# A change to a kernel

A Trainium2 kernel in raw Bass. Each change is traced through the code before it is run; then its result is given, and at the end why.

## The inputs

From the reference program:

~~~python
kernel_name = 'mk_flamingo_gated_d2_seqx_r8_daa9d4'
~~~

The reference program's inputs, by name, type and shape:

~~~text
x: float32 [16, 64, 256]
ctx_2048: float32 [16, 64, 256]
g_xattn: float32 [2]
g_ffn: float32 [2]
L0_xattn_ln_w: float32 [256]
L0_xattn_ln_b: float32 [256]
L0_xattn_wq: float32 [2048, 256]
L0_xattn_wq_scale: float32 []
L0_xattn_q_in_scale: float32 [256]
L0_xattn_wqx: float32 [2048, 256]
L0_xattn_wqx_scale: float32 []
L0_xattn_qx_in_scale: float32 [256]
L0_xattn_wk: float32 [1024, 256]
L0_xattn_wk_scale: float32 []
L0_xattn_k_in_scale: float32 [256]
L0_xattn_wv: float32 [1024, 256]
L0_xattn_wv_scale: float32 []
L0_xattn_v_in_scale: float32 [256]
L0_xattn_w_kv_x: float32 [2048, 256]
L0_xattn_qln_w: float32 [128]
L0_xattn_qln_b: float32 [128]
L0_xattn_kln_w: float32 [128]
L0_xattn_kln_b: float32 [128]
L0_xattn_qxln_w: float32 [128]
L0_xattn_qxln_b: float32 [128]
L0_xattn_kxln_w: float32 [128]
L0_xattn_kxln_b: float32 [128]
L0_xattn_wproj: float32 [256, 4096]
L0_xattn_proj_w_scale: float32 []
L0_xattn_proj_in_scale: float32 []
L0_xattn_proj_smooth: float32 [4096]
L0_ffn_router_w: float32 [32, 256]
L0_ffn_w_gate: float32 [32, 256, 96]
L0_ffn_w_up: float32 [32, 256, 96]
L0_ffn_w_down: float32 [32, 96, 256]
L1_xattn_gamma: float32 []
L1_ffn_gate_W_packed: int32 [2048, 128]
L1_ffn_gate_scales: float32 [2048, 8]
L1_ffn_up_W_packed: int32 [2048, 128]
L1_ffn_up_scales: float32 [2048, 8]
L1_ffn_down_W_packed: int32 [256, 1024]
L1_ffn_down_scales: float32 [256, 64]
~~~

## The kernel

This version passes the check below. Parts that the changes do not touch are left out, as marked.

~~~python
from contextlib import ExitStack
import numpy as np
import concourse.bass as bass
from concourse import mybir
ALU = mybir.AluOpType
ACT = mybir.ActivationFunctionType
AX = mybir.AxisListType
F32 = mybir.dt.float32
F32R = mybir.dt.float32r
BF16 = mybir.dt.bfloat16
U16 = mybir.dt.uint16
FP8 = mybir.dt.float8e4
I32 = mybir.dt.int32
P = 128
BATCH, SEQ, HID = 16, 64, 256
TOKENS = BATCH * SEQ
TILES = TOKENS // P
# ... lines 18 to 30 left out
def keep_busy(nc, k, bank, count):
    for _ in range(count):
        nc.tensor.matmul(k.ps[:, bank, :].rearrange("p (r n) -> p r n", r=4), k.ident[:],
                         k.ident[:].unsqueeze(1).broadcast_to([P, 4, P]), start=True, stop=True)
# ... lines 35 to 43 left out
def row_rstd(nc, pool, mv, rstd, half_neg, stats_in, s0, chain, c0, halves=(0, 1), twice=False):
    for f in halves:
        cols = slice(4 * f, 4 * f + 4)
        pool.wait_ge(stats_in, s0 + 8 * f + 8)
        nc.gpsimd.tensor_scalar(rstd[:, cols], mv[:, cols, 1], *((1.0 + EPS, EPS * EPS) if twice else (1.0, EPS)), ALU.mult, ALU.add
# ... lines 49 to 57 left out
def round_to_fp8(nc, chain, y, e, out):
# ... lines 59 to 61 left out
    chain(nc.vector.tensor_tensor(y, y, e, ALU.add))
    chain(nc.vector.tensor_tensor(out, y, e, ALU.subtract))
def gated_attention(nc, k, a):
    x, ident, vec, ps = k.x, k.ident, k.vec, k.ps
    with ExitStack() as st:
# ... lines 67 to 105 left out
        acc = sb("acc", [P, TILES, HID], F32)
        out_scale = sb("out_scale", [P, 1], F32)
        names = ("x_in0", "x_in1", "c_in", "v_in", "ident_in", "stats_done", "row_std_done", "row_normed", "c_high",
# ... lines 109 to 113 left out
                 "out_ready", "out_added", "acc_zeroed", "fin_step", "acc_scaled", "last_ready")
# ... lines 115 to 122 left out
        def is_unit(u):
            return 0 <= u < UNITS
        def cat_bank(u, r):
            return PROJ + 2 if (u, r) == (LAST, 0) else CAT_BANK
        def out_bank(u):
            return PROJ if u == LAST - 1 else CAT_BANK
# ... lines 129 to 151 left out
        def _(pe):
# ... lines 153 to 206 left out
            def values(u, r):
                pe.wait_ge(s["pt_copied"], 2 * u + r + 1)
                if r == 0:
                    pe.wait_ge(s["v_copied"], 4 * u + 4)
                    if 0 < u < LAST:
                        pe.wait_ge(s["out_added"], 2 * u)
                elif u < LAST:
# ... lines 214 to 224 left out
            def outputs(u):
                pe.wait_ge(s["catq_ready"], 2 * u + 2)
                pe.wait_ge(s["wp_lo_done"], u // 2 + 1)
                for j in range(2):
                    for q in range(2):
                        t = 2 * j + q
                        steps = [(f, w) for f in range(2 * HPG) for w in (wp_hi, wp_lo)]
                        for n, (f, w) in enumerate(steps):
                            last = mm(ps[:, out_bank(u) + j, q * HID:q * HID + HID],
                                      catq[:, f // HPG, f % HPG, t * P:t * P + P], w[:, f, :],
                                      start=(n == 0), stop=(n == len(steps) - 1))
                    last.then_inc(s["out_ready"], 1)
# ... lines 237 to 261 left out
            def step(h):
                here = is_unit(h)
# ... lines 264 to 266 left out
                if is_unit(h - 2):
                    turn_probs(h - 2, 1)
                if is_unit(h - 1):
# ... lines 270 to 272 left out
                if is_unit(h - 2):
                    values(h - 2, 1)
                if is_unit(h - 1):
# ... lines 276 to 280 left out
                if is_unit(h - 1):
                    turn_probs(h - 1, 0)
                if is_unit(h - 2):
# ... lines 284 to 287 left out
                if is_unit(h - 1):
# ... lines 289 to 302 left out
        def _(act):
# ... lines 304 to 309 left out
            def output_weights_high(g):
                act.wait_ge(s["wp_in"], 16 * g + 16)
                if g > 0:
                    act.wait_ge(s["out_ready"], 4 * g)
# ... lines 314 to 363 left out
            def step(h):
                g, here = h // 2, is_unit(h)
# ... lines 366 to 370 left out
                if is_unit(h - 2):
# ... lines 372 to 374 left out
                if is_unit(h - 1):
                    exponent(h - 1, 0)
                if is_unit(h - 2):
# ... lines 378 to 391 left out
                if is_unit(h - 1):
# ... lines 393 to 401 left out
                if is_unit(h - 1):
# ... lines 403 to 417 left out
                                         ).then_inc(s["affine_done"], 1)
                if q >= 2:
                    act.wait_ge(s["quantised"], q - 1)
                for c in range(CH):
                    act.wait_ge(s["affine_done"], CH * q + c + 1)
                    for t in range(4):
                        nc.scalar.activation(scaled16[:, q % 2, c, t, :], lnT[:, c * 256:c * 256 + 256], ACT.Copy,
                                             scale=r_in[:, CH * t + c:CH * t + c + 1]).then_inc(s["scaled"], 1)
            def tail():
                exponent(LAST, 0)
                probs_out(LAST - 1, 1)
                take(LAST - 1, 1)
                exponent(LAST, 1)
                probs_out(LAST, 0)
                take(LAST, 0)
                probs_out(LAST, 1)
                take(LAST, 1)
            scale_rows(0)
            for c in range(CH):
                weights_high(0, c)
            scale_rows(1)
            scale_rows(2)
            for h in range(UNITS):
                step(h)
            tail()
        @block.gpsimd
        def _(pool):
            nc.gpsimd.memset(k.eps[:], EPS)
            nc.gpsimd.memset(k.half_neg[:], -0.5).then_inc(s["row_std_done"], 1)
            pool.wait_ge(s["row_std_done"], 1)
            row_rstd(nc, pool, mv, row_std, k.half_neg, s["stats_done"], 0, s["row_std_done"], 1, twice=True)
            nc.gpsimd.memset(acc[:], 0.0).then_inc(s["acc_zeroed"], 1)
            def rstd_of(h, i):
                n = 4 * h + i
                pool.wait_ge(s["sq_done"], n + 1)
                if n >= 2:
                    pool.wait_ge(s["normed"], n - 1)
                nc.gpsimd.tensor_tensor(rstd[:, i % 2, :], sumsq[:, i % 2, :], k.eps[:, 0:6], ALU.add
                                        ).then_inc(s["rstd_step"], 1)
                pool.wait_ge(s["rstd_step"], n + 1)
                nc.gpsimd.tensor_tensor(rstd[:, i % 2, :], rstd[:, i % 2, :], k.half_neg[:, 0:6], ALU.pow
                                        ).then_inc(s["rstd_ready"], 1)
            def normalise_probs(u, r):
                pool.wait_ge(s["rtotal_done"], 2 * u + r + 1)
                nc.gpsimd.tensor_tensor(probs[:, r], probs[:, r], total[:, r, :].unsqueeze(2).broadcast_to([P, 8, SEQ]),
                                        ALU.mult).then_inc(s["probs_ready"], 1)
            def step(h):
                g, here = h // 2, is_unit(h)
                if here:
                    rstd_of(h, 0)
                    rstd_of(h, 1)
                if is_unit(h - 1):
                    normalise_probs(h - 1, 0)
                if here:
                    rstd_of(h, 2)
                    rstd_of(h, 3)
                if is_unit(h - 1):
                    normalise_probs(h - 1, 1)
            def tail():
                g = GROUPS - 1
                pool.wait_ge(s["wp_hi_done"], g + 1)
                for f in range(2 * HPG):
                    last = nc.gpsimd.tensor_tensor(wp_lo[:, f, :], wp_in[:, f, :], wp_hi[:, f, :].bitcast(F32), ALU.subtract)
                last.then_inc(s["wp_lo_done"], 1)
                normalise_probs(LAST, 0)
                normalise_probs(LAST, 1)
            for h in range(UNITS):
                step(h)
            tail()
        @block.vector
        def _(dve):
            def quantise_rows(j):
                n = [0]
                def chain(ins):
                    n[0] += 1
                    if n[0] == 5:
                        ins.then_inc(s["quantised"], 1)
                    else:
                        ins.then_inc(s["x_round"], 1)
                        dve.wait_ge(s["x_round"], 4 * j + n[0])
                dve.wait_ge(s["scaled"], 8 * j + 8)
                if j > 0:
                    dve.wait_ge(s["quantised"], j)
                round_to_fp8(nc, chain, scaled16[:, j % 2], power16[:], xq[:, :, :, j * 256:j * 256 + 256].rearrange("p k c n -> p c k n"))
            def sum_weights(g, c):
                if c == 0:
                    dve.wait_ge(s["w_in"], 16 * g + 16)
                nc.vector.tensor_reduce(w_mean[:, c, :], w_in[:, c, 0:CENTRED * P].rearrange("p (b d) -> p b d", b=CENTRED),
                                        AX.X, ALU.add).then_inc(s["wt_summed"], 1)
            def centre_weights(g, c):
                dve.wait_ge(s["wt_summed"], CH * g + c + 1)
                rows = w_in[:, c, 0:CENTRED * P].rearrange("p (b d) -> p b d", b=CENTRED)
                nc.vector.scalar_tensor_tensor(rows, w_mean[:, c, :].unsqueeze(2).broadcast_to([P, CENTRED, HD]), -1.0 / HD, rows,
                                               ALU.mult, ALU.add).then_inc(s["wt_centred"], 1)
            def weights_low(g, c):
                dve.wait_ge(s["wt_hi_done"], CH * g + c + 1)
                for cols, kind in W_BLOCKS:
                    low, high = wt_lo[:, g % 2, c, cols], wt_hi[:, g % 2, c, cols].bitcast(F32)
# ... lines 516 to 536 left out
            def queries(h, i):
                t = 4 * (h % 2) + i
                dve.wait_ge(s["tq_ready"], 4 * h + i + 1)
                for r in range(2):
                    last = nc.vector.tensor_scalar(qT[:, r, 2 * t:2 * t + 2].rearrange("p b h s -> p h b s"),
                                                   ps[:, PROJ + 2 * (i % 2), 256 * r:256 * r + 256].rearrange("p (h b s) -> p h b s", h=HPG, b=2),
                                                   vec[:, V_HLN + 2 * r:V_HLN + 2 * r + 1],
                                                   vec[:, V_HLN + 2 * r + 1:V_HLN + 2 * r + 2], ALU.mult, ALU.add)
# ... lines 545 to 554 left out
            def totals(u, r):
                dve.wait_ge(s["exp_done"], 2 * u + r + 1)
                nc.vector.tensor_reduce(total[:, r, :], probs[:, r], AX.X, ALU.add).then_inc(s["total_done"], 1)
                dve.wait_ge(s["total_done"], 2 * u + r + 1)
                nc.vector.reciprocal(total[:, r, :], total[:, r, :]).then_inc(s["rtotal_done"], 1)
            def quantise(u, r):
                dve.wait_ge(s[f"cat_taken{r}"], 2 * u + 2)
                if 0 < u < LAST:
                    dve.wait_ge(s["out_ready"], 2 * u)
# ... lines 564 to 572 left out
            def add_outputs(u, j):
                dve.wait_ge(s["out_ready"], 2 * u + j + 1)
                at = 4 * (u % 2) + 2 * j
                rows = acc[:, at:at + 2, :].rearrange("p t o -> p (t o)")
                nc.vector.tensor_tensor(rows, rows, ps[:, out_bank(u) + j, :], ALU.add).then_inc(s["out_added"], 1)
            def add_to_rows(first, count):
                rows = x[:, first:first + count, :].rearrange("p t o -> p (t o)")
                nc.vector.scalar_tensor_tensor(rows, acc[:, first:first + count, :].rearrange("p t o -> p (t o)"), out_scale[:, 0:1],
                                               rows, ALU.mult, ALU.add).then_inc(s["acc_scaled"], 1)
            def tail():
                half = TILES // 2
                totals(LAST - 1, 1)
                nc.vector.tensor_scalar(out_scale[:], vec[:, S_PW:S_PW + 1], vec[:, S_PI:S_PI + 1], k.gain[:, 0:1],
                                        ALU.mult, ALU.mult).then_inc(s["fin_step"], 1)
                shift(LAST, 0)
                dve.wait_ge(s["fin_step"], 1)
                dve.wait_ge(s["out_added"], 2 * (LAST - 1))
                add_to_rows(half, half)
                totals(LAST, 0)
                shift(LAST, 1)
                quantise(LAST - 1, 0)
                totals(LAST, 1)
                quantise(LAST - 1, 1)
                quantise(LAST, 0)
                quantise(LAST, 1)
                for j in range(2):
                    add_outputs(LAST - 1, j)
                dve.wait_ge(s["out_added"], 2 * LAST)
                add_to_rows(0, half)
                dve.wait_ge(s["acc_scaled"], 2)
                for t in range(half):
                    dve.wait_ge(s["last_ready"], t + 1)
                    nc.vector.scalar_tensor_tensor(x[:, half + t, :], ps[:, LAST_BANKS[t], 0:HID], out_scale[:, 0:1], x[:, half + t, :],
                                                   ALU.mult, ALU.add)
            def step(h):
                g, here = h // 2, is_unit(h)
                ahead = g + 1 < GROUPS
                if here:
                    normalise(h, 0)
                if is_unit(h - 1):
                    shift(h - 1, 0)
                if here:
                    normalise(h, 1)
                    queries(h, 0)
                if is_unit(h - 1):
                    totals(h - 1, 0)
                if h == 0:
                    quantise_rows(2)
                if ahead and h % 2 == 0:
                    sum_weights(g + 1, 0)
                    sum_weights(g + 1, 1)
                    centre_weights(g + 1, 0)
                if ahead and h % 2 == 1:
                    weights_low(g + 1, 0)
                if is_unit(h - 2):
                    quantise(h - 2, 1)
                if is_unit(h - 1):
                    shift(h - 1, 1)
                if here:
                    normalise(h, 2)
                if is_unit(h - 2):
                    add_outputs(h - 2, 0)
                if here:
                    normalise(h, 3)
                if is_unit(h - 2):
                    add_outputs(h - 2, 1)
                if here:
                    queries(h, 2)
                if ahead and h % 2 == 1:
                    weights_low(g + 1, 1)
                if ahead and h % 2 == 0:
                    centre_weights(g + 1, 1)
                if h % 2 == 1 and h < LAST:
                    output_weights_low(g)
                if is_unit(h - 1) and h < LAST:
                    totals(h - 1, 1)
                if h == 0:
                    quantise_rows(3)
                if is_unit(h - 1) and h < LAST:
                    quantise(h - 1, 0)
            row_stats(nc, dve, x, stats, mv, s["stats_done"], 0, ready=lambda n: (s[f"x_in{n // 4}"], 16))
            dve.wait_ge(s["v_in"], 16)
            nc.vector.reciprocal(r_in[:], vec[:, V_IN:V_IN + 8]).then_inc(s["params_ready"], 1)
            nc.vector.reciprocal(r_smooth[:], vec[:, V_SMOOTH:V_SMOOTH + 2 * HEADS].rearrange("p (a h) -> p a h", a=2)
                                 ).then_inc(s["params_ready"], 1)
            for t in range(4):
                nc.vector.tensor_scalar(w_scale[:, CH * t:CH * t + CH], vec[:, V_IN + CH * t:V_IN + CH * t + CH],
                                        vec[:, S_WQ + t:S_WQ + t + 1], None, ALU.mult).then_inc(s["params_ready"], 1)
            row_scale(nc, dve, x, h_rows, mv, row_std, s["row_std_done"], 1, s["row_normed"])
            for c in range(CH):
                sum_weights(0, c)
                centre_weights(0, c)
            quantise_rows(0)
            for c in range(CH):
                weights_low(0, c)
            for c in range(CH):
                dve.wait_ge(s["c_high"], c + 1)
                nc.vector.tensor_tensor(ctx_lo[:, c, :], ctx_in[:, c, :], ctx_hi[:, c, :].bitcast(F32), ALU.subtract
                                        ).then_inc(s["c_low"], 1)
            quantise_rows(1)
            dve.wait_ge(s["acc_zeroed"], 1)
            for h in range(UNITS):
                step(h)
            tail()
class TurnedNorm:
    def __init__(self, nc, k, st, name, interleaved):
        sb = lambda n, shape, dt: st.enter_context(nc.sbuf_tensor(name + n, shape, dt))
        sem = lambda n: st.enter_context(nc.semaphore(name + n))
        self.nc, self.k, self.interleaved = nc, k, interleaved
        self.h = sb("h", [P, TILES, HID], F32)
        self.stats = sb("stats", [P, TILES, 6], F32)
        self.mv = sb("mv", [P, TILES, 2], F32)
        self.rstd = sb("rstd", [P, TILES], F32)
# ... lines 686 to 701 left out
    def tensor(self, pe):
        nc, k = self.nc, self.k
        for j in range(2 * CH):
            half, c = divmod(j, CH)
            if self.interleaved and j == CH:
                keep_busy(nc, k, 7, 2)
# ... lines 708 to 721 left out
C_GROUP = P // C_ROWS
class Context:
    def __init__(self, nc, k, a, st):
        sb = lambda n, shape, dt: st.enter_context(nc.sbuf_tensor("context_" + n, shape, dt))
        self.nc, self.k, self.a = nc, k, a
        self.rows = sb("rows", [P, TILES, HID], F32)
        self.split = sb("split", [P, BATCH, HID], F32R)
# ... lines 729 to 747 left out
    def scalar(self, act, par):
        act.wait_ge(self.rows_in, 16)
        split_high(self.nc.scalar.copy, self.split, self.rows, 0, TILES, self.high, (par,))
# ... lines 751 to 755 left out
    def vector(self, dve, par):
        dve.wait_ge(self.high, par + 1)
        split_low(self.nc, self.split, self.rows, 0, TILES, None, (par,))
# ... lines 759 to 775 left out
def split_high(copy, split, rows, first, last, done, pars=(0, 1)):
    for par in pars:
        dst = split[0:64].rearrange("p (n b) f -> p n b f", b=2)[:, first:last, par]
        copy(dst, rows[64 * par:64 * par + 64, first:last]).then_inc(done, 1)
def split_low(nc, split, rows, first, last, done, pars=(0, 1)):
    for par in pars:
        pairs = split[:].rearrange("p (n b) f -> p n b f", b=2)[:, first:last, par]
        low = nc.vector.tensor_tensor(pairs[64:128], rows[64 * par:64 * par + 64, first:last], pairs[0:64].bitcast(F32), ALU.subtract)
        if done is not None:
            low.then_inc(done, 1)
class Router:
# ... lines 787 to 836 left out
    def vector_choose(self, dve):
# ... lines 838 to 849 left out
        chain(nc.vector.tensor_reduce(col[:], probs[:], AX.X, ALU.add))
# ... lines 851 to 862 left out
        chain(nc.vector.tensor_reduce(col[:], top[:], AX.X, ALU.add))
# ... lines 864 to 870 left out
class FourBitWeights:
    WALL = 6 * 2 * P
    def __init__(self, nc, k, a, st):
# ... lines 874 to 884 left out
        self.s = {n: st.enter_context(nc.semaphore("ffn_" + n))
                  for n in ("w_in0", "w_in1", "unpack", "w_ready", "w_hi_done", "w_lo_done")}
# ... lines 887 to 892 left out
    def unpack(self, dve, j, b, step, free):
        nc, s, base = self.nc, self.s, 4 * (2 * j + b)
        if step == 0:
            self.arrived(dve, j, b)
            if free:
                dve.wait_ge(s["w_lo_done"], 2 * j + b - 1)
            c = self.codes[:, b].bitcast(U16).rearrange("p a (n w) -> p a n w", w=2)[:, :, :, 0]
            nc.vector.scalar_tensor_tensor(self.spread[:], c, 4, c, ALU.logical_shift_left, ALU.bitwise_or).then_inc(s["unpack"], 1)
        elif step == 1:
            dve.wait_ge(s["unpack"], base + 1)
            nc.vector.tensor_scalar(self.mag[:], self.spread[:], 2, 0x1C1C, ALU.logical_shift_left, ALU.bitwise_and).then_inc(s["unpack"], 1)
        elif step == 2:
            dve.wait_ge(s["unpack"], base + 1)
            nc.vector.tensor_scalar(self.sign[:], self.spread[:], 4, 0x8080, ALU.logical_shift_left, ALU.bitwise_and).then_inc(s["unpack"], 1)
        elif step == 3:
            dve.wait_ge(s["unpack"], base + 3)
            nc.vector.tensor_tensor(self.values[:], self.mag[:], self.sign[:], ALU.bitwise_or).then_inc(s["unpack"], 1)
            dve.wait_ge(s["unpack"], base + 4)
        else:
            nibble = step - 4
            last = nc.vector.scalar_tensor_tensor(
                self.w_all[:, b, :].rearrange("p (a c n) -> p a c n", a=3, c=2)[:, :, nibble, :],
                self.values[:].bitcast(FP8).rearrange("p a (n c) -> p a c n", c=2)[:, :, nibble, :], 64.0,
                self.w_scales[:, b], ALU.mult, ALU.mult)
            if nibble == 1:
                last.then_inc(s["w_ready"], 1)
# ... lines 919 to 939 left out
    def gpsimd_high(self, pool, pieces):
        if 0 in pieces:
            pool.wait_ge(self.s["w_ready"], 1)
        for n in pieces:
            cols = slice(n * LOW_PIECE, n * LOW_PIECE + LOW_PIECE)
            last = self.nc.gpsimd.tensor_copy(self.w_hi[:, 0, cols], self.w_all[:, 0, cols])
        if self.WALL // LOW_PIECE - 1 in pieces:
            last.then_inc(self.s["w_hi_done"], 1)
    def gpsimd_low(self, pool, pieces):
        pool.wait_ge(self.s["w_hi_done"], 1)
        for n in pieces:
            cols = slice(n * LOW_PIECE, n * LOW_PIECE + LOW_PIECE)
            last = self.nc.gpsimd.tensor_tensor(self.w_lo[:, 0, cols], self.w_all[:, 0, cols], self.w_hi[:, 0, cols].bitcast(F32),
                                                ALU.subtract)
        if self.WALL // LOW_PIECE - 1 in pieces:
            last.then_inc(self.s["w_lo_done"], 1)
    def gpsimd_ahead(self, pool):
        self.turn.gpsimd(pool, halves=(0,))
def gated_mlp(nc, k, a, name, moe, gain):
# ... lines 959 to 962 left out
    ps, x, ident = k.ps, k.x, k.ident
    func = ACT.Silu if moe else ACT.Gelu_apprx_tanh
    G_BANK, U_BANK, R_BANK, OUT = 0, 1, 2, 4
    with ExitStack() as st:
# ... lines 967 to 973 left out
        else:
            w_all, w_hi, w_lo = k.ffn.w_all, k.ffn.w_hi, k.ffn.w_lo
# ... lines 976 to 981 left out
        turn = TurnedNorm(nc, k, st, name, interleaved=False) if moe else k.ffn.turn
# ... lines 983 to 985 left out
        s.update({n: sem(n) for n in ("w_in0", "w_in1", "w_hi_done", "w_lo_done")} if moe else k.ffn.s)
# ... lines 987 to 989 left out
        def _(sp):
            def load(j, b, free):
# ... lines 992 to 998 left out
                else:
                    k.ffn.load(sp, j, b)
# ... lines 1001 to 1035 left out
        def _(pe):
            mm = nc.tensor.matmul
            keep_busy(nc, k, G_BANK, 5 if moe else 2)
# ... lines 1039 to 1074 left out
            def steps(j, first):
                for b in range(2):
                    for blk in range(NBLK):
                        for half in range(2):
# ... lines 1079 to 1082 left out
                            elif not first:
# ... lines 1084 to 1101 left out
        def _(act):
# ... lines 1103 to 1122 left out
            def steps(j, first):
                for b in range(2):
                    for blk in range(NBLK):
                        for half in range(2):
# ... lines 1127 to 1129 left out
                            elif not first:
# ... lines 1131 to 1162 left out
        def _(dve):
# ... lines 1164 to 1179 left out
            def steps(j, first):
                for b in range(2):
                    for blk in range(NBLK):
                        for half in range(2):
# ... lines 1184 to 1187 left out
                            if not moe and not (isinstance(j, int) and j == STEPS // 2 - 1) and n % (2 * NBLK) > 0:
                                for step in range(2 * (n % (2 * NBLK)) - 2, 2 * (n % (2 * NBLK))):
                                    k.ffn.unpack(dve, j + 1, b, step, True)
# ... lines 1191 to 1197 left out
            else:
                k.ffn.vector_last_stats(dve)
# ... lines 1200 to 1205 left out
            for q in range(TILES // 2):
                dve.wait_ge(s["turned"], q + 1)
                rows = x[:, 2 * q:2 * q + 2, :].rearrange("p t o -> p (t o)")
                nc.vector.scalar_tensor_tensor(rows, ps[:, q, :], k.gain[:, gain:gain + 1], rows, ALU.mult, ALU.add
# ... lines 1210 to 1227 left out
def channel_attention(nc, k, a):
    x, ident, vec, ps = k.x, k.ident, k.vec, k.ps
    k.late_stack = ExitStack()
    k.ffn = FourBitWeights(nc, k, a, k.late_stack)
    with ExitStack() as st:
# ... lines 1233 to 1238 left out
        split = sb("split", [P, BATCH, HID], F32R)
        c_split, cT = k.context.split, k.context.turned
# ... lines 1241 to 1247 left out
        part = sb("part", [P, HID], F32)
        s = {n: sem(n) for n in ("stats_done", "rstd_step", "row_normed", "h_high", "rest_high", "h_low", "rest_low",
                                 "a_ready", "a_taken", "b_ready", "b_taken", "pv_done", "values_set",
                                 "out_taken", "inverted", "scaled", "turned_back", "weighed")}
        A_BANK, B_BANK, OUT_BANK = 0, 4, 7
        PAIRS = C_HEADS // 2
        FIRST_TILES = 2
        block = st.enter_context(nc.Block())
        def a_use(b, what):
            return (PAIRS + 1) * b + what
        TURN = PAIRS
        b_use = {}
        for b, group in ((0, 0), (0, 1), (1, 0), (1, 1)):
            b_use["rows", b, group] = len(b_use)
        for b in range(BATCH):
            for kind, what in (("rows", 0), ("head", 0), ("head", 1), ("head", 2), ("head", 3), ("head", 4), ("head", 5),
                               ("rows", 1), ("head", 6), ("head", 7)):
                if kind == "head":
                    b_use[kind, b, what] = len(b_use)
                elif b + 2 < BATCH:
                    b_use[kind, b + 2, what] = len(b_use)
        def cut(head):
            group, j = divmod(head, C_GROUP)
            return group, slice(C_ROWS * j, C_ROWS * j + C_ROWS)
        def scale_rows(engine, b, t):
            to, rows = slice(64 * (b % 2), 64 * (b % 2) + 64), slice(64 * t, 64 * t + 64)
            dst = weighed[to, :].rearrange("p (b r t d) -> p t b r d", r=2, t=2, d=C_DIM)[:, t]
            src = turned[rows, b % 2].rearrange("p (b h r d) -> p h b r d", h=2, r=2, d=C_DIM)[:, 0]
            return engine.tensor_tensor(dst, src, inv[rows, b % 2].unsqueeze(3).broadcast_to([64, HID // 32, 2, C_DIM]), ALU.mult)
        @block.sync
        def _(sp):
            k.ffn.load(sp, 0, 0)
            k.ffn.load(sp, 0, 1)
        @block.tensor
        def _(pe):
            mm = nc.tensor.matmul
            def replicate(b, group):
                n = b_use["rows", b, group]
                if n >= 3:
                    pe.wait_ge(s["b_taken"], n - 2)
                if 2 <= b < 2 * FIRST_TILES and group == 0:
                    pe.wait_ge(s["h_low"], b // 2 * 2 + 2)
                elif b >= 2 * FIRST_TILES and group == 0:
                    pe.wait_ge(s["rest_low"], 2)
                for which, src in enumerate((split, c_split)):
                    last = mm(ps[:, B_BANK + n % 3, which * HID:which * HID + HID], spread[:, 2 * group + which, :], src[:, b, :],
                              start=True, stop=True)
                last.then_inc(s["b_ready"], 1)
            def row_scores(b, pair):
                n = a_use(b, pair)
                if pair % 2 == 0:
                    pe.wait_ge(s["b_taken"], b_use["rows", b, pair // 2] + 1)
                if n >= 2:
                    pe.wait_ge(s["a_taken"], n - 1)
                for qt in range(CH):
                    for e in range(2):
                        group, rows = cut(2 * pair + e)
                        last = mm(ps[:, A_BANK + 2 * (n % 2) + e, qt * HID:qt * HID + HID], qk_rows[rows, b % 3, group, 0, qt * P:qt * P + P],
                                  qk_rows[rows, b % 3, group, 1, :], start=True, stop=True)
                last.then_inc(s["a_ready"], 1)
            def turn_maxima(b):
                n = a_use(b, TURN)
                pe.wait_ge(s["a_taken"], n)
                for qt in range(CH):
                    last = nc.tensor.transpose(ps[:, A_BANK + 2 * (n % 2), qt * P:qt * P + P], mx[:, qt, :], ident[:])
                last.then_inc(s["a_ready"], 1)
            def column_scores(b, pair):
                n = b_use["head", b, 2 * pair]
                if pair == 0:
                    pe.wait_ge(s["a_taken"], a_use(b, TURN) + 1)
                for e in range(2):
                    pe.wait_ge(s["b_taken"], n + e - 2)
                    group, rows = cut(2 * pair + e)
                    mm(ps[:, B_BANK + (n + e) % 3, :].rearrange("p (c n) -> p c n", c=CH), minus[rows, group, :],
                       mT[rows, b % 2, :].unsqueeze(1).broadcast_to([C_ROWS, CH, HID]), start=True, stop=False)
                for c in range(CH):
                    for e in range(2):
                        group, rows = cut(2 * pair + e)
                        last = mm(ps[:, B_BANK + (n + e) % 3, c * HID:c * HID + HID], qk_rows[rows, b % 3, group, 1, c * P:c * P + P],
                                  qk_rows[rows, b % 3, group, 0, :], start=False, stop=(c == CH - 1))
                        if c == CH - 1:
                            last.then_inc(s["b_ready"], 1)
            def spare(count):
                for _ in range(count):
                    mm(ps[:, OUT_BANK, HID:2 * HID], spread[:, 0, :], c_split[:, 0, :], start=False, stop=False, skip_group_check=True)
            def weigh(b, turn):
                pe.wait_ge(s["b_taken"], b_use["head", b, 4 * turn + 3] + 1)
                if turn == 0:
                    pe.wait_ge(s["values_set"], b + 1)
                    if b > 0:
                        pe.wait_ge(s["out_taken"], b)
                for c in range(CH):
                    for quarter in range(4):
                        t, e = divmod(quarter, 2)
                        last = mm(ps[32 * quarter:32 * quarter + 32, OUT_BANK, 0:HID], vmask[:, b % 2, c, 2 * turn + t + 4 * e, :],
                                  probs[:, 4 * turn + quarter, c * HID:c * HID + HID],
                                  start=(turn == 0 and c == 0), stop=(turn == 1 and c == CH - 1))
                last.then_inc(s["pv_done"], 1)
            keep_busy(nc, k, OUT_BANK, 5)
            pe.wait_ge(s["h_low"], 2)
            replicate(0, 0)
            replicate(0, 1)
            row_scores(0, 0)
            replicate(1, 0)
            row_scores(0, 1)
            replicate(1, 1)
            for pair in range(2, PAIRS):
                row_scores(0, pair)
                keep_busy(nc, k, OUT_BANK, 1)
            turn_maxima(0)
            row_scores(1, 0)
            for b in range(BATCH):
                if b + 2 < BATCH:
                    replicate(b + 2, 0)
                if b + 1 < BATCH:
                    row_scores(b + 1, 1)
                column_scores(b, 0)
                if b > 0:
                    weigh(b - 1, 1)
                else:
                    spare(4)
                if b + 1 < BATCH:
                    row_scores(b + 1, 2)
                if b == 0:
                    spare(4)
                column_scores(b, 1)
                if b == 0:
                    spare(4)
                if b + 1 < BATCH:
                    row_scores(b + 1, 3)
                column_scores(b, 2)
                if b + 2 < BATCH:
                    replicate(b + 2, 1)
                weigh(b, 0)
                if b == 0:
                    spare(10)
                column_scores(b, 3)
                if b + 1 < BATCH:
                    turn_maxima(b + 1)
                if b + 2 < BATCH:
                    row_scores(b + 2, 0)
            weigh(BATCH - 1, 1)
        @block.scalar
        def _(act):
            def take_rows(b, group):
                n = b_use["rows", b, group]
                act.wait_ge(s["b_ready"], n + 1)
                nc.scalar.copy(qk_rows[:, b % 3, group].rearrange("p w n -> p (w n)"), ps[:, B_BANK + n % 3, :]).then_inc(s["b_taken"], 1)
            def exponent(b, head):
                n = b_use["head", b, head]
                act.wait_ge(s["b_ready"], n + 1)
                if b > 0 and head % 4 == 0:
                    act.wait_ge(s["pv_done"], 2 * (b - 1) + head // 4 + 1)
                nc.scalar.activation(probs[:, head, :], ps[:, B_BANK + n % 3, :], ACT.Exp, scale=float(C_DIM) ** -0.5
                                     ).then_inc(s["b_taken"], 1)
            for t in range(FIRST_TILES):
                act.wait_ge(s["row_normed"], t + 1)
                split_high(nc.scalar.copy, split, h, t, t + 1, s["h_high"])
            for b in range(2):
                for group in range(2):
                    take_rows(b, group)
            for b in range(BATCH):
                if b + 2 < BATCH:
                    take_rows(b + 2, 0)
                for head in range(6):
                    exponent(b, head)
                if b + 2 < BATCH:
                    take_rows(b + 2, 1)
                for head in range(6, C_HEADS):
                    exponent(b, head)
            k.ffn.scalar_ahead(act)
        @block.gpsimd
        def _(pool):
            def values(b):
                if b >= 2:
                    pool.wait_ge(s["pv_done"], 2 * (b - 1))
                flat = vmask[:, b % 2].rearrange("p c h m -> p c (h m)")
                for head in range(C_HEADS):
                    col = head * C_ROWS + head // 2 % 2 * C_DIM
                    src = cT[:, :, 64 * b + head * C_DIM:64 * b + head * C_DIM + C_DIM]
                    last = nc.gpsimd.tensor_copy(flat[:, :, col:col + C_DIM], src)
                last.then_inc(s["values_set"], 1)
            def scale_values(b):
                pool.wait_ge(s["inverted"], b + 1)
                pool.wait_ge(s["values_set"], min(b + 3, BATCH))
                if b >= 2:
                    pool.wait_ge(s["turned_back"], b // 2)
                for t in range(2):
                    scale_rows(nc.gpsimd, b, t).then_inc(s["scaled"], 1)
                    pool.wait_ge(s["scaled"], 2 * b + t + 1)
            def add_values(i):
                pool.wait_ge(s["turned_back"], i + 1)
                nc.gpsimd.tensor_tensor(x[:, i, :], x[:, i, :], part[:], ALU.add).then_inc(s["weighed"], 1)
                pool.wait_ge(s["weighed"], i + 1)
            row_rstd(nc, pool, mv, rstd, k.half_neg, s["stats_done"], 0, s["rstd_step"], 0)
            pool.wait_ge(k.context.values_scaled, 1)
            values(0)
            values(1)
            pool.wait_ge(s["row_normed"], TILES)
            for par in range(2):
                pool.wait_ge(*((s["values_set"], 2) if par == 0 else (s["rest_high"], 1)))
                dst = split[0:64].rearrange("p (n b) f -> p n b f", b=2)[:, FIRST_TILES:TILES, par]
                nc.gpsimd.tensor_copy(dst, h[64 * par:64 * par + 64, FIRST_TILES:TILES]).then_inc(s["rest_high"], 1)
            pool.wait_ge(s["rest_high"], 2)
            for b in range(2, BATCH):
                values(b)
                if b > 2 and b % 2 == 0:
                    add_values(b // 2 - 2)
                scale_values(b - 2)
                if 7 <= b <= 8:
                    k.ffn.gpsimd_high(pool, range(2 * (b - 7), 2 * (b - 7) + 2))
                if 9 <= b <= 10:
                    k.ffn.gpsimd_low(pool, range(2 * (b - 9), 2 * (b - 9) + 2))
            add_values(TILES - 2)
            scale_values(BATCH - 2)
            k.ffn.gpsimd_ahead(pool)
        @block.vector
        def _(dve):
            def maxima(b, pair):
                n = a_use(b, pair)
                dve.wait_ge(s["a_ready"], n + 1)
                group, j = divmod(2 * pair, C_GROUP)
                dst = mx[:].rearrange("p q (j r) -> p j q r", j=C_GROUP)[:, j:j + 2, :, group]
                bank = A_BANK + 2 * (n % 2)
                nc.vector.tensor_reduce(dst, ps[:, bank:bank + 2, :].rearrange("p e (q l) -> p e q l", q=CH), AX.X, ALU.max
                                        ).then_inc(s["a_taken"], 1)
            def take_maxima(b):
                n = a_use(b, TURN)
                dve.wait_ge(s["a_ready"], n + 1)
                nc.vector.tensor_copy(mT[:, b % 2], ps[:, A_BANK + 2 * (n % 2), 0:HID]).then_inc(s["a_taken"], 1)
            def turn_values(b):
                dve.wait_ge(s["pv_done"], 2 * (b + 1))
                if b >= 2:
                    dve.wait_ge(s["scaled"], 2 * (b - 1))
                nc.vector.transpose(turned[:, b % 2], ps[:, OUT_BANK, 0:HID]).then_inc(s["out_taken"], 1)
            def invert(b):
                dve.wait_ge(s["out_taken"], b + 1)
                nc.vector.reciprocal(inv[:, b % 2], turned[:, b % 2].rearrange("p (b r) -> p b r", r=32)[:, :, 2 * C_DIM:2 * C_DIM + 2]
                                     ).then_inc(s["inverted"], 1)
            def last_scale(b):
                dve.wait_ge(s["inverted"], b + 1)
                for t in range(2):
                    scale_rows(nc.vector, b, t).then_inc(s["scaled"], 1)
            def turn_back(i):
                dve.wait_ge(s["scaled"], 4 * i + 4)
                if i > 0:
                    dve.wait_ge(s["weighed"], i)
                nc.vector.transpose(part[:], weighed[:]).then_inc(s["turned_back"], 1)
            def last_add(i):
                dve.wait_ge(s["turned_back"], i + 1)
                nc.vector.tensor_tensor(x[:, i, :], x[:, i, :], part[:], ALU.add).then_inc(s["weighed"], 1)
            row_stats(nc, dve, x, stats, mv, s["stats_done"], 0)
            row_scale(nc, dve, x, h, mv, rstd, s["rstd_step"], 0, s["row_normed"])
            for t in range(FIRST_TILES):
                dve.wait_ge(s["h_high"], 2 * t + 2)
                split_low(nc, split, h, t, t + 1, s["h_low"])
            for pair in range(PAIRS):
                maxima(0, pair)
            take_maxima(0)
            maxima(1, 0)
            for b in range(BATCH):
                if b == 1:
                    dve.wait_ge(s["rest_high"], 2)
                    split_low(nc, split, h, FIRST_TILES, TILES, s["rest_low"])
                if b + 1 < BATCH:
                    maxima(b + 1, 1)
                if b > 2 and b % 2 == 1:
                    turn_back((b - 3) // 2)
                if b + 1 < BATCH:
                    maxima(b + 1, 2)
                if b == BATCH - 1:
                    k.ffn.vector_stats_ahead(dve, s["weighed"])
                if b > 0:
                    turn_values(b - 1)
                if b + 1 < BATCH:
                    maxima(b + 1, 3)
                if b > 0:
                    invert(b - 1)
                if 1 <= b <= 12:
                    k.ffn.unpack(dve, 0, (b - 1) // 6, (b - 1) % 6, False)
                if b + 1 < BATCH:
                    take_maxima(b + 1)
                if b + 2 < BATCH:
                    maxima(b + 2, 0)
            k.ffn.vector_ahead(dve, s["weighed"])
            turn_values(BATCH - 1)
            invert(BATCH - 1)
            last_scale(BATCH - 1)
            turn_back(TILES - 1)
            last_add(TILES - 1)
def build(nc, a, out, stages):
    k = Core()
    k.out = out
    with ExitStack() as ctx:
        sb = lambda name, shape, dt: ctx.enter_context(nc.sbuf_tensor(name, shape, dt))
        k.x = sb("x_rows", [P, TILES, HID], F32)
        k.ident = sb("ident", [P, P], F32)
        k.vec = sb("vec", [P, N_VEC], F32)
        k.gain = sb("gain", [P, 4], F32)
        k.eps = sb("eps", [P, 8], F32)
        k.half_neg = sb("half_neg", [P, 8], F32)
        k.ps = ctx.enter_context(nc.psum_tensor("ps", [P, 8, 512], F32))
        for stage in stages:
            stage(nc, k, a)
def pack_vectors(v):
    col = lambda n: np.ascontiguousarray(np.asarray(v[n]).reshape(-1, P).T)
    row = lambda n, i=0: np.broadcast_to(np.asarray(v[n]).reshape(-1)[i], (P, 1))
    parts = [col(n) for n in ("L0_xattn_ln_w", "L0_xattn_ln_b", "L0_xattn_q_in_scale", "L0_xattn_qx_in_scale",
                              "L0_xattn_k_in_scale", "L0_xattn_v_in_scale", "L0_xattn_qln_w", "L0_xattn_qln_b",
                              "L0_xattn_qxln_w", "L0_xattn_qxln_b", "L0_xattn_kln_w", "L0_xattn_kln_b",
                              "L0_xattn_kxln_w", "L0_xattn_kxln_b", "L0_xattn_proj_smooth")]
    parts += [row(n, i) for n, i in (("L0_xattn_wq_scale", 0), ("L0_xattn_wqx_scale", 0), ("L0_xattn_wk_scale", 0),
                                     ("L0_xattn_wv_scale", 0), ("L0_xattn_proj_w_scale", 0),
                                     ("L0_xattn_proj_in_scale", 0), ("g_xattn", 0), ("g_xattn", 1),
                                     ("g_ffn", 0), ("g_ffn", 1), ("L1_xattn_gamma", 0))]
    return np.ascontiguousarray(np.concatenate(parts, axis=1))
def lay_out(inputs):
    v = {n: np.asarray(x) for n, x in inputs.items()}
    arrays = {"x": v["x"], "ctx": v["ctx_2048"], "vec": pack_vectors(v)}
    arrays["ident"] = np.eye(P, dtype=np.float32)
    by_group = lambda n, heads: v["L0_xattn_" + n].reshape(-1, GROUPS, heads * HD, CH, P).transpose(0, 1, 4, 3, 2)
    blocks = [by_group("wq", HPG)[0], by_group("wqx", HPG)[0], by_group("wk", 1)[0], *by_group("w_kv_x", 1), by_group("wv", 1)[0]]
# ... lines 1570 to 1575 left out
    for group in range(2):
        for which, low in enumerate((product % 2, product // 2)):
            source = 64 * low + (2 * group + head // 2 + C_GROUP * (head % 2)) * C_DIM + channel
            spread[source, group, which, row] = 1.0
    arrays["spread"] = spread.reshape(P, 4, P)
    minus = np.zeros((P, 2, P), np.float32)
    for group in range(2):
        minus[group::C_ROWS, group, :] = -1.0
# ... lines 1584 to 1589 left out
    rows = np.arange(EXPERTS * EXPERT_ROWS) // EXPERT_ROWS
# ... lines 1591 to 1610 left out
~~~

## The check

Each version is built for the chip and then run in the instruction-level simulator with its race detector on. The run must end, and the outputs must be finite and agree with the reference within bounds. A version can fail by a data race, a semaphore race, a deadlock, NaN or inf, wrong values, a read of memory that it has not written, or a refusal by the build. The simulator fills memory that was never written with NaN and refuses most reads of bytes that still belong to an earlier tile. The race detector takes semaphore waits and drains, with what follows from them, as order. Queue order serves between TensorE's matmuls and transposes, except in the row-tile case below; on another engine it does not order a compute instruction's write after an earlier compute instruction's read, whatever the distance. It also counts as data races, when nothing orders them, two engines on one PSUM bank and 32-partition quadrant, reads included; two matmuls from different row tiles of one tiling mode into one bank and quadrant; and two Pool instructions in which different Q7 cores both read or both write the same 16 partitions, the cores being counted from each operand's start partition. A wait on an engine's compute instruction covers its earlier compute instructions. Most reads of SBUF or PSUM bytes last written under another tensor's name are refused, padding included.

## Change 1, to the kernel above

~~~diff
--- before.py
+++ after.py
@@ -457,6 +457,11 @@
                 pool.wait_ge(s["rstd_step"], n + 1)
                 nc.gpsimd.tensor_tensor(rstd[:, i % 2, :], rstd[:, i % 2, :], k.half_neg[:, 0:6], ALU.pow
                                         ).then_inc(s["rstd_ready"], 1)
+            def add_outputs(u, j):
+                pool.wait_ge(s["out_ready"], 2 * u + j + 1)
+                at = 4 * (u % 2) + 2 * j
+                rows = acc[:, at:at + 2, :].rearrange("p t o -> p (t o)")
+                nc.gpsimd.tensor_tensor(rows, rows, ps[:, out_bank(u) + j, :], ALU.add).then_inc(s["out_added"], 1)
             def normalise_probs(u, r):
                 pool.wait_ge(s["rtotal_done"], 2 * u + r + 1)
                 nc.gpsimd.tensor_tensor(probs[:, r], probs[:, r], total[:, r, :].unsqueeze(2).broadcast_to([P, 8, SEQ]),
@@ -471,6 +476,9 @@
                 if here:
                     rstd_of(h, 2)
                     rstd_of(h, 3)
+                if is_unit(h - 2):
+                    for j in range(2):
+                        add_outputs(h - 2, j)
                 if is_unit(h - 1):
                     normalise_probs(h - 1, 1)
             def tail():
@@ -630,12 +638,8 @@
                     shift(h - 1, 1)
                 if here:
                     normalise(h, 2)
-                if is_unit(h - 2):
-                    add_outputs(h - 2, 0)
                 if here:
                     normalise(h, 3)
-                if is_unit(h - 2):
-                    add_outputs(h - 2, 1)
                 if here:
                     queries(h, 2)
                 if ahead and h % 2 == 1:
~~~

### Trace

1. The hunks in order.
Hunk 1 adds `add_outputs(u, j)` to the gpsimd block. It waits on `out_ready`, reads and writes `acc[:, at:at + 2, :]`, reads `ps[:, out_bank(u) + j, :]`, and increments `out_added`.
Hunk 2 calls it from the gpsimd `step(h)` for j = 0 and 1 when `is_unit(h - 2)`, between `rstd_of(h, 3)` and `normalise_probs(h - 1, 1)`.
Hunk 3 removes both vector-side calls `add_outputs(h - 2, 0)` and `add_outputs(h - 2, 1)` from the vector `step(h)`. The vector definition stays, and its `tail()` still calls it for `LAST - 1`.

2. Operand legality of the new instruction. The line is `nc.gpsimd.tensor_tensor(rows, rows, ps[:, out_bank(u) + j, :], ALU.add)`. `k.ps` comes from `nc.psum_tensor("ps", [P, 8, 512], F32)`, and `ps = k.ps` is unpacked at the top of `gated_attention`. The second input is therefore a PSUM operand of 128 partitions by 512 fp32, one whole bank. The Trainium skill's PSUM page states that GpSimd has no PSUM read or write port, and that any GpSimd op with a PSUM operand fails the back end's verifier with "GPSIMD Instructions cannot access PSUM".

3. Is the line reached when the kernel is built? The loops are Python loops unrolled at trace time: `for h in range(UNITS): step(h)`. With `is_unit(u)` meaning `0 <= u < UNITS`, the call first runs at h = 2 with u = 0, provided UNITS exceeds 2. `TILES // 2` and `2 * LAST` do not fix UNITS, and its definition is left out. However, `step` takes `g = h // 2`, the tail treats `LAST - 1` apart, and `0 < u < LAST` guards exist. `out_added` is waited on for `2 * (LAST - 1)` before the tail adds anything, so all earlier increments must come from `step`. With UNITS = 2 the guards and the `ahead` groups would be idle, and W heads cut into GROUPS would be one group. `is_unit(h - 2)` branches in every engine's `step` serve u = 0 onward, so the instruction is emitted.

4. Does any wrapper send the PSUM operand elsewhere? The call is made on `nc.gpsimd` directly, not through an engine-agnostic op, and there is no copy to SBUF before it. Every other gpsimd operand printed (among them `rstd`, `sumsq`, `probs`, `total`, `wp_lo`, `acc` in the memset) is an allocated tensor used as SBUF; none is `ps`. Nothing in the diff moves the bank's contents, so the illegal operand stands.

5. Shapes. `rows` is [128, 512] after the rearrange of [128, 2, 256], and the bank slice is [128, 512]. These match, both are F32, and the start is on a bank boundary. Shape and dtype give no separate refusal.

6. Semaphore counts, for u = 0: wait `out_ready` >= 1, add, `out_added` = 1; then wait >= 2, add, `out_added` = 2. For u = 1: waits 3 and 4, `acc` tiles 4 to 7, `out_added` to 4. Last in `step`, u = LAST - 2: `out_ready` 2 * LAST - 3 and 2 * LAST - 2, `out_added` ends at 2 * (LAST - 1). The vector tail waits `dve.wait_ge(s["out_added"], 2 * (LAST - 1))` before `add_to_rows(half, half)`, so the hand-over count holds. The tail's own two adds raise it to 2 * LAST, which the next wait names.

7. Could the two incrementing engines race on `out_added`? The vector tail increments come after that wait of 2 * (LAST - 1), which only the full gpsimd set can meet. They are ordered.

8. Is `acc` zeroed before the pool add? `memset(acc[:], 0.0)` is earlier on Pool and increments `acc_zeroed`; Pool itself has no wait on it. Cores own the same partitions in both instructions, but the detector takes no queue order for write then read on Pool. For u = 0 an indirect chain exists: vector waits `acc_zeroed` before `step(0)`, and its later quantised results feed `out_ready`. That closes the first use. For u = 2 over u = 0, same tiles 0 to 3, PE's `values` waits `out_added` >= 2 * u = 4 before unit 2's output, which covers u = 0 as well.

9. Could Pool block for ever? At h = 2 Pool waits `out_ready` for u = 0 before `normalise_probs(1, 1)`. The PE order of `outputs(h - 2)` against consumers of `probs_ready` sits in left-out lines of the PE `step`, so this remains open. It would matter only once a build succeeded.

10. Weighing. Semaphore totals agree and the acc ordering closes. The PSUM operand on gpsimd is certain on every schedule and is met before any simulation; a possible hang ranks below it. The forecast is that the build refuses the kernel, at the gpsimd add whose input is `ps[:, out_bank(u) + j, :]`.

Verdict before the run: the build refuses it (chance of passing: 2 in 100).

### Result

The version was refused by the build.

~~~text
ValueError: I-5308 (InstTensorTensor): ins[1], tensor 'ps', is in PSUM, which the Pool engine (nc.gpsimd) cannot read or write, and the compiler refuses it. Issue this instruction on nc.vector or nc.scalar, or give it a tensor in SBUF
  line 443, in gated_attention: @block.gpsimd
  line 493, in _: step(h)
  line 481, in step: add_outputs(h - 2, j)
  line 464, in add_outputs: nc.gpsimd.tensor_tensor(rows, rows, ps[:, out_bank(u) + j, :], ALU.add).then_inc(s["out_added"], 1)
~~~

## Trying a fix

Step 2 found it: the message's `ins[1]`, tensor `ps`, is the bank slice that line 464 gives `nc.gpsimd.tensor_tensor`, reached through lines 481 and 493. Vector must first copy each bank into SBUF; Pool then adds that copy to `acc`, keeping the addition on Pool.

~~~diff
--- before.py
+++ after.py
@@ -106,4 +106,5 @@
         acc = sb("acc", [P, TILES, HID], F32)
         out_scale = sb("out_scale", [P, 1], F32)
+        out_stage = sb("out_stage", [P, 2 * HID], F32)
         names = ("x_in0", "x_in1", "c_in", "v_in", "ident_in", "stats_done", "row_std_done", "row_normed", "c_high",
                  "c_low", "params_ready", "rows_turned", "affine_done", "scaled", "x_round", "quantised",
@@ -112,5 +113,5 @@
                  "tq_copied", "tk_copied", "scores_ready", "max_done", "shifted", "exp_done", "total_done",
                  "rtotal_done", "probs_ready", "pt_ready", "pt_copied", "pv_ready", "cat_taken0", "cat_taken1", "round_step", "catq_ready",
-                 "out_ready", "out_added", "acc_zeroed", "fin_step", "acc_scaled", "last_ready")
+                 "out_ready", "out_added", "out_staged", "acc_zeroed", "fin_step", "acc_scaled", "last_ready")
         s = {n: sem("g_" + n) for n in names}
         block = st.enter_context(nc.Block())
@@ -459,8 +460,8 @@
                                         ).then_inc(s["rstd_ready"], 1)
             def add_outputs(u, j):
-                pool.wait_ge(s["out_ready"], 2 * u + j + 1)
+                pool.wait_ge(s["out_staged"], 2 * u + j + 1)
                 at = 4 * (u % 2) + 2 * j
                 rows = acc[:, at:at + 2, :].rearrange("p t o -> p (t o)")
-                nc.gpsimd.tensor_tensor(rows, rows, ps[:, out_bank(u) + j, :], ALU.add).then_inc(s["out_added"], 1)
+                nc.gpsimd.tensor_tensor(rows, rows, out_stage[:], ALU.add).then_inc(s["out_added"], 1)
             def normalise_probs(u, r):
                 pool.wait_ge(s["rtotal_done"], 2 * u + r + 1)
@@ -584,4 +585,9 @@
                 rows = acc[:, at:at + 2, :].rearrange("p t o -> p (t o)")
                 nc.vector.tensor_tensor(rows, rows, ps[:, out_bank(u) + j, :], ALU.add).then_inc(s["out_added"], 1)
+            def stage_outputs(u, j):
+                dve.wait_ge(s["out_ready"], 2 * u + j + 1)
+                if 2 * u + j > 0:
+                    dve.wait_ge(s["out_added"], 2 * u + j)
+                nc.vector.tensor_copy(out_stage[:], ps[:, out_bank(u) + j, :]).then_inc(s["out_staged"], 1)
             def add_to_rows(first, count):
                 rows = x[:, first:first + count, :].rearrange("p t o -> p (t o)")
@@ -639,6 +645,10 @@
                 if here:
                     normalise(h, 2)
+                if is_unit(h - 2):
+                    stage_outputs(h - 2, 0)
                 if here:
                     normalise(h, 3)
+                if is_unit(h - 2):
+                    stage_outputs(h - 2, 1)
                 if here:
                     queries(h, 2)
~~~

Pool now reads only SBUF. Waits on `out_staged` and `out_added` alternate copy and add, guarding the single buffer and chaining every `acc` update after the zeroing. `out_added` still frees the bank. Pool reaches its adds before the `normalise_probs(h - 1, 1)` that needs later vector totals, so no cycle shows. Remaining risks are 2 KiB more SBUF per partition, one more semaphore, and the left-out PE order. Chance of passing: 86 in 100.

The patched version was refused by the build.

~~~text
AssertionError: ran out of SBUF while allocating tensor out_stage (dt.float32[128, 512]); need 2048B, have 1244B (base=228100, top=229344)
  line 1622, in kernel: build(nc, a, out, (gated_attention, mixture_of_experts, channel_attention, nvfp4_mlp))
  line 1565, in build: stage(nc, k, a)
  line 108, in gated_attention: out_stage = sb("out_stage", [P, 2 * HID], F32)
  line 67, in <lambda>: sb = lambda name, shape, dt: st.enter_context(nc.sbuf_tensor(name, shape, dt))
~~~

### A second try, on top of the first

The PSUM refusal is gone, but the staging buffer of the first try does not fit. Line 108 asks for `out_stage` as float32[128, 512], so 512 * 4 = 2048 bytes per partition, while base 228100 leaves 229344 - 228100 = 1244. The refusal comes from that buffer's size alone. A buffer of one 256-column row tile takes 256 * 4 = 1024 bytes and leaves at most 220. A repair must therefore pass each bank through it in two halves. `out_added` must still rise once per bank, since PE's `values` and the vector tail count it so. The first half's addition gets its own semaphore, `out_half_added`, which permits the second copy; `out_staged` counts copies. The copies go behind `normalise(h, 3)`, because the second one now waits for Pool, which adds only after `rstd_of(h, 3)`.

~~~diff
--- before.py
+++ after.py
@@ -106,5 +106,5 @@
         acc = sb("acc", [P, TILES, HID], F32)
         out_scale = sb("out_scale", [P, 1], F32)
-        out_stage = sb("out_stage", [P, 2 * HID], F32)
+        out_stage = sb("out_stage", [P, HID], F32)
         names = ("x_in0", "x_in1", "c_in", "v_in", "ident_in", "stats_done", "row_std_done", "row_normed", "c_high",
                  "c_low", "params_ready", "rows_turned", "affine_done", "scaled", "x_round", "quantised",
@@ -113,5 +113,5 @@
                  "tq_copied", "tk_copied", "scores_ready", "max_done", "shifted", "exp_done", "total_done",
                  "rtotal_done", "probs_ready", "pt_ready", "pt_copied", "pv_ready", "cat_taken0", "cat_taken1", "round_step", "catq_ready",
-                 "out_ready", "out_added", "out_staged", "acc_zeroed", "fin_step", "acc_scaled", "last_ready")
+                 "out_ready", "out_added", "out_staged", "out_half_added", "acc_zeroed", "fin_step", "acc_scaled", "last_ready")
         s = {n: sem("g_" + n) for n in names}
         block = st.enter_context(nc.Block())
@@ -460,8 +460,9 @@
                                         ).then_inc(s["rstd_ready"], 1)
             def add_outputs(u, j):
-                pool.wait_ge(s["out_staged"], 2 * u + j + 1)
                 at = 4 * (u % 2) + 2 * j
-                rows = acc[:, at:at + 2, :].rearrange("p t o -> p (t o)")
-                nc.gpsimd.tensor_tensor(rows, rows, out_stage[:], ALU.add).then_inc(s["out_added"], 1)
+                for q in range(2):
+                    pool.wait_ge(s["out_staged"], 4 * u + 2 * j + q + 1)
+                    nc.gpsimd.tensor_tensor(acc[:, at + q, :], acc[:, at + q, :], out_stage[:], ALU.add
+                                            ).then_inc(s["out_added" if q else "out_half_added"], 1)
             def normalise_probs(u, r):
                 pool.wait_ge(s["rtotal_done"], 2 * u + r + 1)
@@ -589,5 +590,8 @@
                 if 2 * u + j > 0:
                     dve.wait_ge(s["out_added"], 2 * u + j)
-                nc.vector.tensor_copy(out_stage[:], ps[:, out_bank(u) + j, :]).then_inc(s["out_staged"], 1)
+                for q in range(2):
+                    if q == 1:
+                        dve.wait_ge(s["out_half_added"], 2 * u + j + 1)
+                    nc.vector.tensor_copy(out_stage[:], ps[:, out_bank(u) + j, q * HID:q * HID + HID]).then_inc(s["out_staged"], 1)
             def add_to_rows(first, count):
                 rows = x[:, first:first + count, :].rearrange("p t o -> p (t o)")
@@ -645,10 +649,9 @@
                 if here:
                     normalise(h, 2)
-                if is_unit(h - 2):
-                    stage_outputs(h - 2, 0)
                 if here:
                     normalise(h, 3)
                 if is_unit(h - 2):
-                    stage_outputs(h - 2, 1)
+                    for j in range(2):
+                        stage_outputs(h - 2, j)
                 if here:
                     queries(h, 2)
~~~

The buffer's 1024 bytes fit in the reported 1244, provided no left-out line allocates more than what remains afterwards. Each copy waits for the previous addition and each addition for its copy, four pairs per unit, while `out_added` keeps two per unit. That chain also orders repeated `acc` updates. The remaining doubts are a left-out PE or scalar wait that needed the first addition before `normalise(h, 3)`, and the added semaphores. Chance of passing: 85 in 100.

The patched version passed the check.

The run confirms that the half-bank buffer fits and the handshake passes; the patched version was not run on a chip. The patch cures the fault. It keeps a vector copy per half bank, moves the first behind `normalise(h, 3)`, and its single buffer lets no copy run beside an addition. "Vector must first copy" is too strong: ScalarE may read PSUM too. So is "must therefore pass each bank through it in two halves": smaller pieces also fit. "From that buffer's size alone" is too narrow as well: the allocations already open left only 1244 bytes. The new position was not tested alone, and whether it is needed stays open, because the lines that raise `sq_done`, for which `rstd_of(h, 3)` waits, are left out.

## Why change 1 failed

The deciding rule is that GpSimd has no PSUM access; the builder's refusal and the Trainium skill's PSUM page agree on it. It is applied to the operand when the instruction is built, before any wait or bank order counts. Before the change, the same addition was issued on the vector queue, which may read PSUM, with one PSUM input.

The first try met a second rule: a tensor's bytes per partition must fit in what the open SBUF allocations leave. The kernel before the change needed no staging buffer, because the vector addition read the bank directly.

On a chip. The build refuses this version, so no program exists and nothing reaches a chip.

The trace in hindsight. The forecast was right. Step 2 decided it: a PSUM slice as an operand of a Pool instruction.

Step 3 inferred that the call is emitted although the value of `UNITS` is left out; the message's call path confirms it. Step 8 closed the zeroing order through a chain whose middle, from the vector `quantise` to the PE's `out_ready`, is partly left out. Step 9 left a possible Pool wait cycle open for the same reason. The first refusal settled neither. The patched version orders the zeroing by printed lines: the vector block waits on `acc_zeroed` before the unit loop, and Pool's addition waits on `out_staged`, which a later vector copy raises. Its run ended, so its own Pool waits form no deadlock. The direct form, with Pool waiting on `out_ready` and reading the bank, was never run.

The counts in step 6 recompute: the last `step` call waits for 2 * LAST - 3 and 2 * LAST - 2, leaving `out_added` at 2 * (LAST - 1). The patched version keeps that total, since only the second half of each bank raises `out_added`.

To carry over. When an instruction is moved from the vector queue to Pool, trace each operand to its allocation before studying semaphores: one that comes from `psum_tensor` makes the move illegal. If it is to be staged through SBUF instead, count the free bytes per partition first.
